# A change to a kernel

A Trainium2 kernel in raw Bass. Each change is traced through the code before it is run; then its result is given, and at the end why.

## The inputs

The reference program's inputs, by name, type and shape:

~~~text
x: float32 [8, 512, 512]
ctx_2048: float32 [8, 77, 1024]
mask_S_fk1: float32 [512]
mask_S_fk0: float32 [512]
L0_xattn_Wq: float32 [512, 1024]
L0_xattn_Wk: float32 [1024, 1024]
L0_xattn_Wv: float32 [1024, 1024]
L0_xattn_Wo: float32 [1024, 512]
L0_xattn_bo: float32 [512]
L0_xattn_token_indices_A: int32 [2]
L0_xattn_token_indices_B: int32 [2]
L1_xattn_wq: float32 [512, 512]
L1_xattn_wk: float32 [1024, 128]
L1_xattn_wv: float32 [1024, 128]
L1_xattn_wo: float32 [512, 512]
L1_xattn_norm_w: float32 [512]
L2_xattn_Wq: float32 [512, 1024]
L2_xattn_Wk: float32 [1024, 1024]
L2_xattn_Wv: float32 [1024, 1024]
L2_xattn_Wo: float32 [1024, 512]
L2_xattn_bo: float32 [512]
L2_xattn_token_indices_A: int32 [2]
L2_xattn_token_indices_B: int32 [2]
L3_xattn_wq: float32 [512, 512]
L3_xattn_wk: float32 [1024, 128]
L3_xattn_wv: float32 [1024, 128]
L3_xattn_wo: float32 [512, 512]
L3_xattn_norm_w: float32 [512]
~~~

## The kernel

This version passes the check below. Parts that the changes do not touch are left out, as marked.

~~~python
from contextlib import ExitStack
import concourse.bass as bass
from concourse import mybir
F32 = mybir.dt.float32
F32R = mybir.dt.float32r
I32 = mybir.dt.int32
ALU = mybir.AluOpType
ACT = mybir.ActivationFunctionType
AX_X = mybir.AxisListType.X
P = 128
B, TOK, D = 8, 512, 512
CTX, CW = 77, 1024
ROWS = B * CTX
KC = CW // P
XC = D // P
PAIRS = 2
GROUPS, GH = 4, 4
TILES = TOK // P
# ... lines 19 to 22 left out
BLK = 256
HALF = ROWS // 2
SUPPRESS, EPS = 20.0, 1e-5
VROWS = [min(P, ROWS - P * r) for r in range(-(-ROWS // P))]
class Kind:
    def __init__(self, name, heads_wide, kv_blocks, pieces, out_chunks):
# ... lines 29 to 31 left out
        self.pieces = pieces
        self.O = out_chunks
        self.DH = 128 * heads_wide // GH
        self.key_dmas = 2 if name == "A" else GH
def value_pieces(width, outs):
    blocks, pieces = [], []
    for n in range(3):
        for h in range(GH):
            lo, hi = max(h * CTX, n * CH), min((h + 1) * CTX, n * CH + CHUNK_ROWS[n])
            if lo < hi:
                key = (n, h * outs // GH)
                if key not in blocks:
                    blocks.append(key)
                pieces.append((h, lo - h * CTX, hi - h * CTX, blocks.index(key), lo - n * CH))
    return blocks, pieces
KIND_A = Kind("A", 2, *value_pieces(64, 2), 8)
KIND_B = Kind("B", 1, *value_pieces(32, 1), 4)
RING = 3
UNITS = B * GROUPS
# ... lines 51 to 57 stand in the diff
           ("wqA0", 1, 2, (36, 37, 38, 39)), ("wqA1", 1, 3, (40, 41, 42, 43)),
           ("woA0", 1, 0, (63, 64, 65, 65)), ("woA1", 1, 1, (67, 67, 68, 68)),
           ("wqB", 1, 2, (93, 93, 94, 94)), ("woB", 1, 3, (96, 97, 98, 99))]
PIECES = [(name, p, part, c, at[c]) for name, p, part, at in WEIGHTS for c in range(4)]
def kind(u):
    return KIND_B if u // UNITS % 2 else KIND_A
def part_of_queries(layer):
    return (0, 0, 2, 2)[layer]
def part_of_outputs(layer):
    return (2, 1, 0, 3)[layer]
class Plan:
    def __init__(self):
        queries = [("q", 0, m) for m in range(kind(0).Q)]
        acc = []
        for s in range(STEPS):
            if s + 1 < NU:
                queries += [("q", s + 1, m) for m in range(kind(s + 1).Q)]
            if self.stats_at(s) is not None:
                queries.append(("stats", self.stats_at(s)))
            if 0 <= s - 2 < NU:
                acc += [("pv", s - 2, m) for m in range(kind(s - 2).Q)]
            acc += [("proj", gb, m) for gb, m in self.projections(s)]
        self.q = {item: n for n, item in enumerate(queries)}
# ... lines 81 to 105 stand in the diff
        return gb % B + B * (gb // (2 * B))
    def batch_before(self, gb):
        return gb - 1 if gb % B else gb - B - 1
    def square_count(self, gb, k):
        return XC * self.b_batch(gb) + k + 1
    def sums_before(self, gb, k):
        return (XC - 1) * self.b_batch(gb) + max(k - 1, 0)
    def keys_count(self, u):
        return 16 * sum(kind(v).key_dmas for v in range(u % 2, u + 1, 2))
    def vals_count(self, u):
        return 16 * sum(len(kind(v).pieces) for v in range(u % 2, u + 1, 2))
# ... lines 117 to 120 left out
    def weights_ready(self, what, layer):
        names = {"q": ("wqA1", "wqB"), "o": ("woA1", "woB")}[what]
        found = [n for n, piece in enumerate(PIECES) if piece[1] == layer // 2 and piece[0] == names[layer % 2]]
        return found[-1] + 1 if found else 0
    def scaled_before(self, n):
        return sum(piece[0] == "wqB" for piece in PIECES[:n + 1])
    def part_free(self, n):
        def queried(u):
            return "q", self.q[("q", u, kind(u).Q - 1)] + 1
        def projected(layer):
            return "acc", self.acc[("proj", B * layer + B - 1, XC - 1)] + 1
        i, c = divmod(n, 4)
        if i < 2 or c:
            return None
        return {2: queried(UNITS - 3), 3: queried(UNITS - 1), 4: projected(0), 5: projected(0),
                6: queried(2 * UNITS - 1), 7: projected(1), 8: queried(3 * UNITS - 3), 9: queried(3 * UNITS - 1)}[i]
def three_passes(pe, out, weights, moving, start, stop):
# ... lines 138 to 146 stand in the diff
            return ctx.enter_context(nc.sbuf_tensor(name, shape, dt))
        self.w_s = sb("w_s", [P, 4, 2, PART], F32R)
        self.x_s = sb("x_s", [P, 2, 2, XC, TOK], F32R)
        self.ident = sb("ident", [P, P], F32)
        self.mean_w = sb("mean_w", [P, 1], F32)
        self.mhalf = sb("mhalf", [P, TILES], F32)
        self.mask_s = sb("mask_s", [P, TOK], F32R)
        self.hit_s = sb("hit_s", [P, PAIRS, SC], F32R)
        self.bo = sb("bo", [P, PAIRS, XC], F32)
        self.nw = sb("nw", [P, PAIRS, XC], F32)
def context_block(nc, lasting, ctxT, kvw, k_scr, v_scr, k1_scr, v1_scr, x_in, wqA, boA, normB, masks, tokens,
                  token_words):
    NJ = PAIRS * GROUPS + 1
    assert NJ == B + 1
    with ExitStack() as ctx:
        def sb(name, shape, dt):
            return ctx.enter_context(nc.sbuf_tensor(name, shape, dt))
        def sem(name):
            return ctx.enter_context(nc.semaphore(name))
# ... lines 166 to 170 left out
        banks = [ctx.enter_context(nc.psum_tensor(f"ctx_bank{i}", [P, 512], F32)) for i in range(8)]
        w_A, x_s, ident, mean_w, mhalf = lasting.w_s, lasting.x_s, lasting.ident, lasting.mean_w, lasting.mhalf
        mask_s, hit_s, bo, nw = lasting.mask_s, lasting.hit_s, lasting.bo, lasting.nw
        w_s = w_A[:, 2:4]
# ... lines 175 to 179 left out
        ctx_loaded = [sem(f"ctx_loaded{n}") for n in range(KC // 2)]
        first_loaded = [sem(f"first_loaded{n}") for n in range(KC // 2)]
        first_hi, first_lo = sem("first_hi"), sem("first_lo")
        w_loaded = [sem("kw_loaded"), sem("vw_loaded")]
        ctx_hi, ctx_lo = sem("ctx_hi"), sem("ctx_lo")
        w_hi, w_lo = [sem("kw_hi"), sem("vw_hi")], [sem("kw_lo"), sem("vw_lo")]
        k_mm, v_mm = sem("k_mm"), sem("v_mm")
        k_hi, k_lo, v_hi, v_lo = sem("k_hi"), sem("k_lo"), sem("v_hi"), sem("v_lo")
        k_stored, v_stored = sem("k_stored"), sem("v_stored")
        consts, cleared, setup_loaded, chain = map(sem, ("consts", "setup_cleared", "setup_loaded", "dve_chain"))
        late_loaded = [sem("x_first"), sem("wq_first"), sem("wq_second")]
        late_hi, late_lo = sem("late_hi"), sem("late_lo")
# ... lines 192 to 203 left out
        def _(sp):
# ... lines 205 to 216 left out
            for j in range(NJ):
                for slot in range(2):
# ... lines 219 to 224 left out
                    elif slot == 0:
# ... lines 226 to 252 left out
        def _(act):
            def split_weights(slot, j):
                if j:
                    act.wait_ge(w_loaded[slot], 16 * (j + slot))
                    if slot == 0:
                        act.wait_ge(k_mm, 4 * j)
                    else:
                        act.wait_ge(v_mm, NV * j)
                else:
                    act.wait_ge(w_loaded[slot], 16)
                act.activation(w_s[:, slot, 0], w_raw[:, slot], ACT.Copy).then_inc(w_hi[slot], 1)
# ... lines 264 to 279 left out
            for k in range(KC):
                if k % 2 == 0:
                    act.wait_ge(first_loaded[k // 2], 16)
                    act.activation(w_s[:, 0, 0, BLK * k:BLK * (k + 2)], w_raw[:, 0, BLK * k:BLK * (k + 2)], ACT.Copy).then_inc(first_hi, 1)
# ... lines 284 to 301 left out
        def _(dve):
            def split_weights(slot, j):
                dve.wait_ge(w_hi[slot], j + slot)
                dve.tensor_tensor(w_s[:, slot, 1], w_raw[:, slot], w_s[:, slot, 0].bitcast(F32), ALU.subtract)\
                   .then_inc(w_lo[slot], 1)
# ... lines 307 to 320 left out
            for k in range(KC):
                if k % 2 == 0:
                    dve.wait_ge(first_hi, k // 2 + 1)
                    dve.tensor_tensor(w_s[:, 0, 1, BLK * k:BLK * (k + 2)], w_raw[:, 0, BLK * k:BLK * (k + 2)],
                                      w_s[:, 0, 0, BLK * k:BLK * (k + 2)].bitcast(F32), ALU.subtract).then_inc(first_lo, 1)
# ... lines 326 to 373 left out
        def _(pool):
# ... lines 375 to 381 left out
            pool.affine_select(out=ident[:, :], in_=ident[:, :], compare_op=ALU.not_equal, fill=1.0, base=0,
                               pattern=[[-1, P]], channel_multiplier=1).then_inc(consts, 1)
            pool.iota(iota_t, [[1, CTX]], base=0, channel_multiplier=0,
                      allow_small_or_imprecise_dtypes=True).then_inc(consts, 1)
        @block.tensor
        def _(pe):
            def keys(n, k):
                m, h = n // 2, n % 2
                mm = three_passes(pe, banks[n][:, 0:HALF],
                                  [w_s[:, 0, s, BLK * k + m * P:BLK * k + m * P + P] for s in range(2)],
                                  [ctx_s[:, s, k, h * HALF:(h + 1) * HALF] for s in range(2)],
                                  k == 0, k == KC - 1)
                if k == KC - 1:
                    mm.then_inc(k_mm, 1)
            def values(r, j):
                if NV * j + r >= 4:
                    pe.wait_ge(v_lo, NV * j + (1 if r == 4 else 0))
                for k in range(KC):
                    mm = three_passes(pe, banks[4 + r % 4][0:VROWS[r], 0:BLK],
                                      [ctx_s[:, s, k, r * P:r * P + VROWS[r]] for s in range(2)],
                                      [w_s[:, 1, s, BLK * k:BLK * (k + 1)] for s in range(2)],
                                      k == 0, k == KC - 1)
                mm.then_inc(v_mm, 1)
# ... lines 405 to 420 left out
def attention_block(nc, lasting, x_in, stream, k_scr, v_scr, k1_scr, v1_scr, wqA, woA, wqB, woB):
    with ExitStack() as ctx:
        def sb(name, shape, dt):
            return ctx.enter_context(nc.sbuf_tensor(name, shape, dt))
        def sem(name):
            return ctx.enter_context(nc.semaphore(name))
        x_front = sb("x_front", [P, RING, TOK], F32)
        x_back = sb("x_back", [P, XC, TOK], F32)
        q_s = sb("q_s", [P, 2, 2, 2, TOK], F32R)
        prob = sb("prob", [P, 2, TILES, SC], F32)
        pT_s = sb("pT_s", [P, 3, 2, TOK], F32R)
        o_s = sb("o_s", [P, 2, 8, TOK], F32R)
# ... lines 433 to 440 left out
        ms = sb("ms", [P, 2, TILES], F32)
        rstd = sb("rstd", [P, 2, TILES], F32)
        w_s, x_s, ident, mean_w, mhalf = lasting.w_s, lasting.x_s, lasting.ident, lasting.mean_w, lasting.mhalf
# ... lines 444 to 446 left out
        q_bank = [bank("q_bank0"), bank("q_bank1")]
        s_bank = [bank("s_bank0"), bank("s_bank1")]
        t_bank = [bank("t_bank0"), bank("t_bank1")]
        acc_bank = [bank("acc_bank0"), bank("acc_bank1")]
        front_loaded = [sem(f"front_loaded{slot}") for slot in range(RING)]
        back_loaded = [sem(f"back_loaded{m}") for m in range(XC)]
        stored = [sem(f"stored{m}") for m in range(XC)]
        keys_loaded = [sem("keys_loaded0"), sem("keys_loaded1")]
        vals_loaded = [sem("vals_loaded0"), sem("vals_loaded1")]
        x_hi, x_lo, x_sq, x_power_sem = map(sem, ("x_hi", "x_lo", "x_sq", "x_power_sem"))
        q_mm, q_hi, q_out = map(sem, ("q_mm", "q_hi", "q_out"))
        s_mm, s_max, s_sub = map(sem, ("s_mm", "s_max", "s_sub"))
# ... lines 459 to 465 stand in the diff
        plan = Plan()
        def after(eng, semaphore, value):
            if value > 0:
                eng.wait_ge(semaphore, value)
# ... lines 470 to 475 stand in the diff
        @block.sync
        def _(sp):
            def load_front(gb, k):
                n = front(gb, k)
                if n >= RING:
                    before = divmod(n - RING, XC)
                    sp.wait_ge(x_lo, n - RING + 1)
                    if kind(GROUPS * (before[0] + 1)).name == "B":
                        sp.wait_ge(x_sq, plan.square_count(before[0] + 1, before[1]))
                src = x_in if gb < B else stream
                sp.dma_start(x_front[:, n % RING], src[gb % B][:, k]).then_inc(front_loaded[n % RING], 16)
            def load_back(gb, m):
                if gb:
                    sp.wait_ge(stored[m], 16 * gb)
                src = x_in if gb < B else stream
                sp.dma_start(x_back[:, m], src[gb % B][:, m]).then_inc(back_loaded[m], 16)
            def load_keys(u):
                g, slot, b, p = u % GROUPS, u % 2, u // GROUPS % B, u // (2 * UNITS)
                if u >= 2:
                    sp.wait_ge(s_mm, TILES * (u - 2) + TILES)
                after(sp, keys_zeroed, plan.keys_zeroed(u))
                if kind(u).name == "A":
# ... lines 498 to 507 left out
            def load_vals(u):
                g, slot, b, p, w = u % GROUPS, u % 2, u // GROUPS % B, u // (2 * UNITS), kind(u).DH
                if u >= 2:
                    sp.wait_ge(acc_mm, plan.acc[("pv", u - 2, kind(u - 2).Q - 1)] + 1)
                after(sp, vals_zeroed, plan.vals_zeroed(u))
                vals = vals_s[:, slot].bitcast(F32)
                for h, t0, t1, blk, row in kind(u).pieces:
                    src = (v_scr[4 * p + g, b, t0:t1, :, w * h:w * h + w] if kind(u).name == "A"
# ... lines 516 to 526 left out
            def store(gb, m):
                sp.wait_ge(acc_out, plan.acc[("proj", gb, m)] + 1)
                sp.dma_start(stream[gb % B][:, m], x_back[:, m]).then_inc(stored[m], 16)
# ... lines 530 to 532 left out
            load_weights(1)
            for k in range(RING):
                load_front(1, k)
            load_keys(1)
            sp.wait_ge(vals_zeroed, 2)
            load_vals(0)
            load_vals(1)
# ... lines 540 to 561 stand in the diff
        def _(pe):
            def scores(u, t):
                slot, out, tok = u % 2, s_bank[t % 2], slice(t * P, t * P + P)
                after(pe, s_sub, TILES * u + t - 1)
                if kind(u).name == "A":
                    pe.matmul(out[:, 0:SC], mask_s[:, tok], hit_s[:, u // (2 * UNITS)], start=True, stop=False)
                    yield
                    keys = keys_s[:, slot].rearrange("q (c h n) -> q c h n", c=2, h=2)
                    for c in range(2):
                        if t == 0:
                            pe.wait_ge(q_out, plan.q[("q", u, c)] + 1)
                            if c == 0:
                                pe.wait_ge(keys_loaded[slot], plan.keys_count(u))
                        cols = out[:, 2 * CTX * c:2 * CTX * (c + 1)]
                        pe.matmul(cols, q_s[:, slot, 0, c, tok], keys[:, c, 0], start=False, stop=False)
                        yield
                        pe.matmul(cols, q_s[:, slot, 0, c, tok], keys[:, c, 1], start=False, stop=False)
                        yield
                        mm = pe.matmul(cols, q_s[:, slot, 1, c, tok], keys[:, c, 0], start=False, stop=c == 1)
                        if c == 1:
                            mm.then_inc(s_mm, 1)
                        yield
                else:
                    if t == 0:
                        pe.wait_ge(q_out, plan.q[("q", u, 0)] + 1)
                        pe.wait_ge(keys_loaded[slot], plan.keys_count(u))
                    keys = keys_s[:, slot].rearrange("q (h n) -> q h n", h=2)
                    three_passes(pe, out[:, 0:SC], [q_s[:, slot, h, 0, tok] for h in range(2)],
                                 [keys[:, h] for h in range(2)], True, True).then_inc(s_mm, 1)
                    yield
            def queries(u):
                gb, base = u // GROUPS, part_of_queries(u // UNITS)
                if u % UNITS == 0:
                    after(pe, w_lo, plan.weights_ready("q", u // UNITS))
                for m in range(kind(u).Q):
                    item = plan.q[("q", u, m)]
                    after(pe, q_out, item - 1)
                    for k in range(XC):
                        if gb and u % GROUPS == 0 and m == 0:
                            pe.wait_ge(x_lo, front(gb, k) + 1)
                        if kind(u).name == "A":
                            g = u % GROUPS
                            col = 1024 * (g % 2) + 256 * k + m * P
                            w = [w_s[:, base + g // 2, h, col:col + P] for h in range(2)]
                        else:
                            col = 512 * k + u % GROUPS * P
                            w = [w_s[:, base, h, col:col + P] for h in range(2)]
                        out = q_bank[item % 2][:, :]
# ... lines 610 to 614 left out
                        mm = pe.matmul(out, w[1], x_now[0], start=False, stop=k == XC - 1)
                        if k == XC - 1:
                            mm.then_inc(q_mm, 1)
                        yield
            def turn(u, n):
# ... lines 620 to 623 left out
                for t in range(TILES):
                    mm = pe.transpose(t_bank[(3 * u + n) % 2][0:rows, t * P:t * P + P],
                                      prob[:, u % 2, t, CH * n:CH * n + rows], ident[:, :])
                mm.then_inc(t_mm, 1)
            def values(u):
                pe.wait_ge(vals_loaded[u % 2], plan.vals_count(u))
                for m in range(kind(u).Q):
                    item = plan.acc[("pv", u, m)]
                    after(pe, acc_out, item - 1)
                    out = acc_bank[item % 2][:, :]
                    mine = [i for i, (_, o) in enumerate(kind(u).blocks) if o == m]
                    for i in mine:
# ... lines 636 to 643 left out
                        mm = pe.matmul(out, v[1], pT_s[0:rows, n, 0], start=False, stop=i == mine[-1])
                        if i == mine[-1]:
                            mm.then_inc(acc_mm, 1)
                        yield
            def project(gb, m):
                u = GROUPS * gb
                last, base = u + GROUPS - 1, part_of_outputs(u // UNITS)
                item = plan.acc[("proj", gb, m)]
                after(pe, acc_out, item - 1)
                if gb % B == 0 and m == 0:
                    pe.wait_ge(w_lo, plan.weights_ready("o", u // UNITS))
                Q = kind(u).Q
                for k in range(kind(u).O):
                    if m == 0 and k >= kind(u).O - Q:
                        pe.wait_ge(acc_out, plan.acc[("pv", last, k - (kind(u).O - Q))] + 1)
                    w = [w_s[:, base + k // 4, h, 512 * (k % 4) + m * P:512 * (k % 4) + m * P + P] for h in range(2)]
                    mm = three_passes(pe, acc_bank[item % 2][:, :], w,
# ... lines 661 to 666 stand in the diff
                after(pe, q_out, item - 1)
                pe.wait_ge(x_power_sem, plan.sums_before(gb, XC))
                for t in range(TILES):
                    mm = pe.matmul(out[:, t:t + 1], x_power[:, t * P:t * P + P], mean_w[:, :],
                                   start=t == 0, stop=t == TILES - 1, skip_group_check=True)
                mm.then_inc(q_mm, 1)
            def run(work, n):
                for _ in range(n):
                    next(work, None)
            def beside(small, large, n):
                for i in range(7):
                    next(small, None)
                    run(large, n * (i + 1) // 7 - n * i // 7)
            run(queries(0), 24)
            for s in range(STEPS):
                q = queries(s + 1) if s + 1 < NU else iter(())
                v = values(s - 2) if 0 <= s - 2 < NU else iter(())
                a = s < NU and kind(s).name == "A"
                def turned(n):
                    if 0 <= s - 1 < NU:
                        turn(s - 1, n)
                if a:
                    half = 12 if kind(s + 1).name == "A" else 6
                    beside(scores(s, 0), q, half)
                    beside(scores(s, 1), q, half)
                    beside(scores(s, 2), v, 6)
                    turned(0)
                    beside(scores(s, 3), v, 6)
                    turned(1)
# ... lines 696 to 720 stand in the diff
                n = front(gb, k)
                act.wait_ge(front_loaded[n % RING], 16 * (n // RING + 1))
                if gb >= 2:
                    act.wait_ge(q_mm, plan.q[("q", GROUPS * gb - 5, kind(GROUPS * gb - 5).Q - 1)] + 1)
                act.activation(x_s[:, gb % 2, 0, k], x_front[:, n % RING], ACT.Copy).then_inc(x_hi, 1)
            def square_x(gb, k):
                n = front(gb, k)
                act.wait_ge(front_loaded[n % RING], 16 * (n // RING + 1))
                if k == 0:
                    if plan.b_batch(gb) >= 1:
                        act.wait_ge(q_mm, plan.q[("stats", plan.batch_before(gb))] + 1)
                    act.activation(x_power[:, :], x_front[:, n % RING], ACT.Square).then_inc(x_sq, 1)
                else:
                    after(act, x_power_sem, plan.sums_before(gb, k))
                    act.activation(xsq[:, :], x_front[:, n % RING], ACT.Square).then_inc(x_sq, 1)
            def exps(u, half):
                if kind(u).name == "A":
                    act.wait_ge(s_sub, TILES * u + 2 * half + 2)
# ... lines 739 to 741 left out
                gb = u // GROUPS
                if half == 0:
                    act.wait_ge(rstd_ready, plan.b_batch(gb) + 1)
                for t in range(2 * half, 2 * half + 2):
                    act.wait_ge(s_sub, TILES * u + t + 1)
                    e = act.activation(prob[:, u % 2, t], prob[:, u % 2, t], ACT.Exp, scale=rstd[:, gb % 2, t:t + 1])
                e.then_inc(p_exp, 1)
            def split_q(u):
                for m in range(kind(u).Q):
                    item = plan.q[("q", u, m)]
                    act.wait_ge(q_mm, item + 1)
                    if m == 0 and u >= 2:
                        act.wait_ge(s_mm, TILES * (u - 2) + TILES)
                    act.activation(q_s[:, u % 2, 0, m], q_bank[item % 2][:, :], ACT.Copy).then_inc(q_hi, 1)
# ... lines 756 to 760 left out
            def split_o(u, m):
                item = plan.acc[("pv", u, m)]
                act.wait_ge(acc_mm, item + 1)
                act.activation(o_s[:, 0, o_chunk(u, m)], acc_bank[item % 2][:, :], ACT.Copy).then_inc(o_hi, 1)
            def split_weights(n):
                name, _, part, c, _ = PIECES[n]
                free = plan.part_free(n)
                act.wait_ge(w_loaded[n % 2], 16 * (n // 2 + 1))
                if name == "wqB":
                    act.wait_ge(w_scaled, plan.scaled_before(n))
                if free:
                    act.wait_ge({"q": q_mm, "acc": acc_mm}[free[0]], free[1])
                act.activation(w_s[:, part, 0, QUARTER * c:QUARTER * (c + 1)], stage[:, n % 2], ACT.Copy).then_inc(w_hi, 1)
            for _ in split_q(0):
                pass
            for s in range(STEPS):
                q = split_q(s + 1) if s + 1 < NU else iter(())
                pv = kind(s - 2).Q if 0 <= s - 2 < NU else 0
                def turned(n):
# ... lines 780 to 818 stand in the diff
                slot = u % 2
                scored = s_bank[t % 2][:, 0:SC].rearrange("q (h n) -> q h n", h=GH)
                top = mx[:, slot, GH * t:GH * t + GH]
                dve.wait_ge(s_mm, TILES * u + t + 1)
                dve.tensor_reduce(top, scored, AX_X, ALU.max).then_inc(s_max, 1)
                if t == 0 and u >= 2:
                    dve.wait_ge(t_mm, 3 * (u - 2) + 3)
                dve.wait_ge(s_max, TILES * u + t + 1)
                dve.tensor_tensor(prob[:, slot, t].rearrange("q (h n) -> q h n", h=GH), scored,
                                  top.unsqueeze(2).broadcast_to([P, GH, CTX]), ALU.subtract).then_inc(s_sub, 1)
            def rest_q(u):
                for m in range(kind(u).Q):
                    item = plan.q[("q", u, m)]
                    dve.wait_ge(q_hi, plan.q_splits[("q", u, m)] + 1)
                    dve.tensor_tensor(q_s[:, u % 2, 1, m], q_bank[item % 2][:, :], q_s[:, u % 2, 0, m].bitcast(F32),
                                      ALU.subtract).then_inc(q_out, 1)
# ... lines 835 to 840 left out
            def rest_o(u, m):
                item, c = plan.acc[("pv", u, m)], o_chunk(u, m)
                dve.wait_ge(o_hi, plan.o_splits[("pv", u, m)] + 1)
                dve.tensor_tensor(o_s[:, 1, c], acc_bank[item % 2][:, :], o_s[:, 0, c].bitcast(F32), ALU.subtract)\
                   .then_inc(acc_out, 1)
            def denominators(u):
                slot = u % 2
                dve.wait_ge(p_exp, 2 * u + 2)
                dve.tensor_reduce(sums[:, slot], prob[:, slot].rearrange("q t (h n) -> q (t h) n", h=GH),
                                  AX_X, ALU.add).then_inc(p_sum, 1)
                dve.wait_ge(p_sum, u + 1)
                dve.reciprocal(rinv[:, slot], sums[:, slot]).then_inc(p_inv, 1)
            def mean_squares(gb):
                item = plan.q[("stats", gb)]
                dve.wait_ge(q_mm, item + 1)
                dve.tensor_scalar(ms[:, gb % 2], q_bank[item % 2][:, 0:TILES], EPS * KIND_B.DH, None, ALU.add)\
                   .then_inc(q_out, 1)
            def add_result(gb, m):
                item, p = plan.acc[("proj", gb, m)], gb // (2 * B)
                dve.wait_ge(acc_mm, item + 1)
                dve.wait_ge(back_loaded[m], 16 * (gb + 1))
                out, here = acc_bank[item % 2][:, :], x_back[:, m]
                if kind(GROUPS * gb).name == "A":
                    dve.scalar_tensor_tensor(out=here, in0=out, scalar=bo[:, p, m:m + 1], in1=here,
                                             op0=ALU.add, op1=ALU.add).then_inc(acc_out, 1)
                else:
                    dve.tensor_tensor(here, out, here, ALU.add).then_inc(acc_out, 1)
            for _ in rest_q(0):
                pass
            for s in range(STEPS):
                q = rest_q(s + 1) if s + 1 < NU else iter(())
                pv = kind(s - 2).Q if 0 <= s - 2 < NU else 0
                def turned(n):
                    if 0 <= s - 1 < NU:
# ... lines 875 to 880 stand in the diff
                    tile_scores(s, 2)
                    if pv == 2:
                        rest_o(s - 2, 0)
                    turned(0)
                    tile_scores(s, 3)
                    if pv:
                        rest_o(s - 2, pv - 1)
                    turned(1)
                    turned(2)
# ... lines 890 to 914 stand in the diff
                n = front(gb, k)
                pool.wait_ge(x_hi, n + 1)
                pool.tensor_tensor(x_s[:, gb % 2, 1, k], x_front[:, n % RING], x_s[:, gb % 2, 0, k].bitcast(F32),
                                   ALU.subtract).then_inc(x_lo, 1)
            def add_square(gb, k):
                pool.wait_ge(x_sq, plan.square_count(gb, k))
                after(pool, x_power_sem, plan.sums_before(gb, k))
                pool.tensor_tensor(x_power[:, :], x_power[:, :], xsq[:, :], ALU.add).then_inc(x_power_sem, 1)
# ... lines 923 to 927 left out
            def rest_weights(n):
                _, _, part, c, _ = PIECES[n]
                here = slice(QUARTER * c, QUARTER * (c + 1))
                pool.wait_ge(w_hi, n + 1)
                pool.tensor_tensor(w_s[:, part, 1, here], stage[:, n % 2], w_s[:, part, 0, here].bitcast(F32),
                                   ALU.subtract).then_inc(w_lo, 1)
            def normalise(u):
                slot = u % 2
                pool.wait_ge(p_inv, u + 1)
                view = prob[:, slot].rearrange("q t (h n) -> q (t h) n", h=GH)
                pool.tensor_tensor(view, view, rinv[:, slot].unsqueeze(2).broadcast_to([P, TILES * GH, CTX]),
                                   ALU.mult).then_inc(p_norm, 1)
            def root(gb):
                pool.wait_ge(q_out, plan.q[("stats", gb)] + 1)
                pool.tensor_tensor(rstd[:, gb % 2], ms[:, gb % 2], mhalf[:, :], ALU.pow).then_inc(rstd_ready, 1)
            for slot in range(2):
                pool.memset(keys_s[:, slot].bitcast(F32), 0.0).then_inc(keys_zeroed, 1)
# ... lines 945 to 950 stand in the diff
                if s < NU:
                    if s + 2 < NU and kind(s + 2) is not kind(s):
                        pool.wait_ge(s_mm, TILES * s + TILES)
                        pool.memset(keys_s[:, s % 2].bitcast(F32), 0.0).then_inc(keys_zeroed, 1)
# ... lines 955 to 968 stand in the diff
    def dram(name, shape, dt=F32, kind="ExternalInput"):
        return nc.dram_tensor(name, shape, dt, kind=kind).ap()
    x_in = dram("x_in", (B, P, XC, TOK))
    ctxT = dram("ctxT", (P, KC, ROWS))
    kvw = dram("kvw", (2 * PAIRS * GROUPS + 2, P, PART))
    wqA, woA = dram("wqA", (PAIRS, 2, P, 2048)), dram("woA", (PAIRS, 2, P, 2048))
    wqB, woB = dram("wqB", (PAIRS, P, 2048)), dram("woB", (PAIRS, P, 2048))
    boA, normB = dram("boA", (P, PAIRS, XC)), dram("normB", (P, PAIRS, XC))
    masks, tokens = dram("masks", (2, TOK)), dram("tokens", (1, 8 * words), I32)
    stream = dram("stream", (B, P, XC, TOK), kind="ExternalOutput")
    k_scr = dram("k_scr", (PAIRS * GROUPS, B, P, 2, 2, CTX), kind="Internal")
    v_scr = dram("v_scr", (PAIRS * GROUPS, ROWS, 2, BLK), kind="Internal")
    k1_scr = dram("k1_scr", (PAIRS, B, P, 2, CTX), kind="Internal")
    v1_scr = dram("v1_scr", (PAIRS, ROWS, 2, P), kind="Internal")
    with ExitStack() as ctx:
# ... lines 984 to 986 left out
        attention_block(nc, lasting, x_in, stream,
                        k_scr,
                        v_scr.rearrange("j (b t) s n -> j b t s n", b=B),
                        k1_scr,
                        v1_scr.rearrange("j (b t) s n -> j b t s n", b=B),
                        wqA, woA, wqB, woB)
def kernel(**inputs):
    import numpy as np
    import concourse.bacc as bacc
    from concourse.bass_utils import run_bass_kernel_spmd as run
# ... lines 997 to 1003 left out
    for l in ("L0", "L2"):
        k, v = blocks(arr(l + "_xattn_Wk")), blocks(arr(l + "_xattn_Wv"))
        for g in range(GROUPS):
# ... lines 1007 to 1010 left out
    A, BB = ("L0", "L2"), ("L1", "L3")
    halves = lambda w, c: np.stack([by_channel(m, c).reshape(P, 2, 2048).transpose(1, 0, 2) for m in w])
    by_unit = lambda m: by_channel(m, XC).reshape(P, XC, 2, 2, BLK).transpose(2, 0, 3, 1, 4).reshape(2, P, PART)
    tokens = np.concatenate([arr(f"{l}_xattn_token_indices_{w}") for l in A for w in "AB"])
    words = tokens.dtype.itemsize // 4
    maps = {
        "x_in": arr("x").transpose(0, 2, 1).reshape(B, XC, P, TOK).transpose(0, 2, 1, 3),
        "ctxT": by_channel(arr("ctx_2048").reshape(ROWS, CW).T, KC),
        "kvw": np.stack(kvw).reshape(-1, P, PART),
        "wqA": np.stack([by_unit(m) for m in two("Wq", A)]),
        "woA": halves(two("Wo", A), 8),
        "wqB": np.stack([by_channel(w, XC).reshape(P, 2048) for w in two("wq", BB)]),
        "woB": np.stack([by_channel(w, XC).reshape(P, 2048) for w in two("wo", BB)]),
        "boA": two("bo", A).reshape(PAIRS, XC, P).transpose(2, 0, 1),
        "normB": two("norm_w", BB).reshape(PAIRS, XC, P).transpose(2, 0, 1),
# ... lines 1026 to 1031 left out
    r = run(nc, [{n: np.ascontiguousarray(a) for n, a in maps.items()}], core_ids=[0])
    out = r.results[0]["stream"]
    return np.ascontiguousarray(out.transpose(0, 2, 1, 3).reshape(B, D, TOK).transpose(0, 2, 1))
~~~

## The check

Each version is built for the chip and then run in the instruction-level simulator with its race detector on. The run must end, and the outputs must be finite and agree with the reference within bounds. A version can fail by a data race, a semaphore race, a deadlock, NaN or inf, wrong values, a read of memory that it has not written, or a refusal by the build. The simulator fills memory that was never written with NaN and refuses most reads of bytes that still belong to an earlier tile. The race detector takes semaphore waits and drains, with what follows from them, as order. Queue order serves between TensorE's matmuls and transposes, except in the row-tile case below; on another engine it does not order a compute instruction's write after an earlier compute instruction's read, whatever the distance. It also counts as data races, when nothing orders them, two engines on one PSUM bank and 32-partition quadrant, reads included; two matmuls from different row tiles of one tiling mode into one bank and quadrant; and two Pool instructions in which different Q7 cores both read or both write the same 16 partitions, the cores being counted from each operand's start partition. A wait on an engine's compute instruction covers its earlier compute instructions. Most reads of SBUF or PSUM bytes last written under another tensor's name are refused, padding included.

## Change 1, to the kernel above

~~~diff
--- before.py
+++ after.py
@@ -51,7 +51,8 @@
 NU = 4 * UNITS
 BATCHES = 4 * B
 STEPS = NU + 2
-CHUNKS_AT = ((0,), (1, 2), (3,), ())
+SPLIT_AT = ((0, 1), (2, 3), (), ())
+SQUARE_AT = ((0, 1), (2,), (3,), ())
 QUARTER = PART // 4
 WEIGHTS = [("woA0", 0, 2, (0, 0, 1, 1)), ("woA1", 0, 3, (2, 2, 3, 3)),
            ("wqB", 0, 0, (29, 29, 30, 30)), ("woB", 0, 1, (32, 33, 34, 35)),
@@ -81,25 +82,31 @@
         self.acc = {item: n for n, item in enumerate(acc)}
         self.q_splits = {item: n for n, item in enumerate(i for i in queries if i[0] == "q")}
         self.o_splits = {item: n for n, item in enumerate(i for i in acc if i[0] == "pv")}
+    def late(self, s):
+        found = self.projections(s)
+        return found[-1:] if s < NU and kind(s).name == "B" else []
     def projections(self, s):
         found = []
-        for gb in range(max(0, s // GROUPS - 3), min(BATCHES, s // GROUPS + 1)):
+        for gb in range(max(0, s // GROUPS - 3), min(BATCHES - 1, s // GROUPS + 1)):
             layer, b = divmod(gb, B)
             for m in range(XC):
                 at = GROUPS * gb + 5
                 if layer % 2 and b < B - 1:
                     at += m
                 elif layer == 1:
-                    at += min(m, 2)
+                    at += m // 2
                 if at == s:
                     found.append((gb, m))
         return found
     def stats_at(self, s):
         gb = (s + 1) // GROUPS
         return gb if (s + 1) % GROUPS == 0 and gb < BATCHES and gb // B % 2 else None
-    def fresh(self, s):
+    def split(self, s):
         gb = s // GROUPS + 1
-        return [(gb, k) for k in CHUNKS_AT[s % GROUPS]] if gb < BATCHES else []
+        return [(gb, k) for k in SPLIT_AT[s % GROUPS]] if 1 <= gb < BATCHES else []
+    def squared(self, s):
+        gb = s // GROUPS + 1
+        return [(gb, k) for k in SQUARE_AT[s % GROUPS]] if 1 <= gb < BATCHES else []
     def pieces(self, s):
         return [n for n, piece in enumerate(PIECES) if piece[4] == s]
     def b_batch(self, gb):
@@ -138,9 +145,6 @@
     pe.matmul(out, weights[0], moving[0], start=start, stop=False)
     pe.matmul(out, weights[0], moving[1], start=False, stop=False)
     return pe.matmul(out, weights[1], moving[0], start=False, stop=stop)
-def wait_apart(eng, semaphore, value, seen):
-    eng.wait_ge(semaphore, value)
-    eng.sem_inc(seen, 1)
 class Lasting:
     def __init__(self, nc, ctx):
         def sb(name, shape, dt):
@@ -459,7 +463,7 @@
         p_exp, p_sum, p_inv, p_norm = map(sem, ("p_exp", "p_sum", "p_inv", "p_norm"))
         t_mm, t_hi, t_lo = map(sem, ("t_mm", "t_hi", "t_lo"))
         acc_mm, o_hi, acc_out = map(sem, ("acc_mm", "o_hi", "acc_out"))
-        rstd_ready = sem("rstd_ready")
+        rstd_ready, end_mm, end_out = sem("rstd_ready"), sem("end_mm"), sem("end_out")
         w_loaded = [sem("w_loaded0"), sem("w_loaded1")]
         w_scaled, w_hi, w_lo = map(sem, ("w_scaled", "w_hi", "w_lo"))
         keys_zeroed, vals_zeroed = sem("keys_zeroed"), sem("vals_zeroed")
@@ -470,6 +474,7 @@
         def o_chunk(u, m):
             b = u // GROUPS % B
             return u % GROUPS * 2 + m if kind(u).name == "A" else b % 2 * 4 + u % GROUPS
+        ends = [q_bank[0], q_bank[1], s_bank[0], s_bank[1]]
         def front(gb, k):
             return XC * (gb - 1) + k
         block = ctx.enter_context(nc.Block())
@@ -540,22 +545,25 @@
             for m in range(XC):
                 load_back(0, m)
             for s in range(STEPS):
-                for gb, k in plan.fresh(s - 1):
-                    n = front(gb, k) + RING
-                    if n // XC + 1 < BATCHES:
-                        load_front(n // XC + 1, n % XC)
                 for n in plan.pieces(s - 1):
                     if n + 2 < len(PIECES):
                         load_weights(n + 2)
-                for gb, m in plan.projections(s - 1):
-                    if gb + 1 < BATCHES:
-                        load_back(gb + 1, m)
                 if s + 2 < NU:
                     load_keys(s + 2)
                 if 2 <= s < NU:
                     load_vals(s)
+                for gb, k in plan.squared(s - 1):
+                    n = front(gb, k) + RING
+                    if n // XC + 1 < BATCHES:
+                        load_front(n // XC + 1, n % XC)
+                for gb, m in plan.projections(s - 1):
+                    if gb + 1 < BATCHES:
+                        load_back(gb + 1, m)
                 for gb, m in plan.projections(s):
                     store(gb, m)
+            for m in range(XC):
+                sp.wait_ge(end_out, m + 1)
+                sp.dma_start(stream[B - 1][:, m], x_back[:, m]).then_inc(stored[m], 16)
             for m in range(XC):
                 sp.wait_ge(stored[m], 16 * BATCHES)
         @block.tensor
@@ -661,6 +669,22 @@
                                       [o_s[:, h, o_chunk(u + k // Q, k % Q)] for h in range(2)],
                                       k == 0, k == kind(u).O - 1)
                 mm.then_inc(acc_mm, 1)
+            def finish(ks):
+                u = NU - GROUPS
+                base = part_of_outputs(3)
+                for k in ks:
+                    pe.wait_ge(acc_out, plan.acc[("pv", u + k, 0)] + 1)
+                    for m in range(XC):
+                        if k == 0:
+                            if m < 2:
+                                pe.wait_ge(q_out, len(plan.q))
+                            else:
+                                pe.wait_ge(s_sub, TILES * NU)
+                        w = [w_s[:, base, h, 512 * k + m * P:512 * k + m * P + P] for h in range(2)]
+                        mm = three_passes(pe, ends[m][:, :], w, [o_s[:, h, o_chunk(u + k, 0)] for h in range(2)],
+                                          k == 0, k == XC - 1)
+                        if k == XC - 1:
+                            mm.then_inc(end_mm, 1)
             def stats(gb):
                 item = plan.q[("stats", gb)]
                 out = q_bank[item % 2]
@@ -696,25 +720,37 @@
                     turned(2)
                     for gb, m in plan.projections(s):
                         project(gb, m)
-                else:
+                    if plan.stats_at(s) is not None:
+                        stats(plan.stats_at(s))
+                elif s < NU:
                     half = 12 if s + 1 < NU and kind(s + 1).name == "A" else 6
-                    if s < NU:
-                        run(scores(s, 0), 1)
-                        run(scores(s, 1), 1)
+                    run(scores(s, 0), 1)
+                    run(scores(s, 1), 1)
                     run(q, half)
-                    if s < NU:
-                        run(scores(s, 2), 1)
-                        run(scores(s, 3), 1)
-                    run(v, 6)
+                    run(scores(s, 2), 1)
+                    run(scores(s, 3), 1)
+                    run(v, 3)
                     turned(0)
                     run(q, half)
-                    run(v, 6)
+                    run(v, 9)
                     turned(1)
+                    if plan.stats_at(s) is not None:
+                        stats(plan.stats_at(s))
+                    turned(2)
                     for gb, m in plan.projections(s):
                         project(gb, m)
+                elif s == NU:
+                    run(v, 9)
+                    for gb, m in plan.projections(s):
+                        project(gb, m)
+                    finish((0, 1))
+                    turned(0)
+                    turned(1)
                     turned(2)
-                if plan.stats_at(s) is not None:
-                    stats(plan.stats_at(s))
+                    finish((2,))
+                else:
+                    run(v, 9)
+                    finish((3,))
         @block.scalar
         def _(act):
             def split_x(gb, k):
@@ -780,39 +816,41 @@
                     if 0 <= s - 1 < NU:
                         split_t(s - 1, n)
                 def fresh_x():
-                    for gb, k in plan.fresh(s):
+                    for gb, k in plan.split(s):
                         split_x(gb, k)
+                    for gb, k in plan.squared(s):
                         if kind(GROUPS * gb).name == "B":
                             square_x(gb, k)
+                def weights():
+                    for n in plan.pieces(s):
+                        split_weights(n)
                 if s < NU and kind(s).name == "A":
                     next(q, None)
                     next(q, None)
-                    fresh_x()
                     exps(s, 0)
                     if pv == 2:
                         split_o(s - 2, 0)
                     turned(0)
+                    weights()
                     if pv:
                         split_o(s - 2, pv - 1)
                     turned(1)
                     turned(2)
                     exps(s, 1)
+                    fresh_x()
                 else:
                     if s < NU:
                         exps(s, 0)
                         exps(s, 1)
-                    fresh_x()
-                    if pv == 2:
-                        split_o(s - 2, 0)
                     turned(0)
                     next(q, None)
                     next(q, None)
-                    if pv:
-                        split_o(s - 2, pv - 1)
+                    for m in range(pv):
+                        split_o(s - 2, m)
                     turned(1)
                     turned(2)
-                for n in plan.pieces(s):
-                    split_weights(n)
+                    fresh_x()
+                    weights()
         @block.vector
         def _(dve):
             def tile_scores(u, t):
@@ -875,6 +913,8 @@
                         rest_t(s - 1, n)
                 if s < NU and kind(s).name == "A":
                     tile_scores(s, 0)
+                    for gb, m in plan.late(s - 1):
+                        add_result(gb, m)
                     next(q, None)
                     tile_scores(s, 1)
                     next(q, None)
@@ -890,25 +930,32 @@
                     denominators(s)
                     for gb, m in plan.projections(s):
                         add_result(gb, m)
+                    if plan.stats_at(s) is not None:
+                        mean_squares(plan.stats_at(s))
                 else:
                     if s < NU:
                         for t in range(TILES):
                             tile_scores(s, t)
-                    if pv == 2:
-                        rest_o(s - 2, 0)
+                    for gb, m in plan.late(s - 1):
+                        add_result(gb, m)
                     turned(0)
+                    if s < NU:
+                        denominators(s)
                     next(q, None)
                     next(q, None)
-                    if pv:
-                        rest_o(s - 2, pv - 1)
-                    if s < NU:
-                        denominators(s)
+                    for m in range(pv):
+                        rest_o(s - 2, m)
                     turned(1)
+                    if plan.stats_at(s) is not None:
+                        mean_squares(plan.stats_at(s))
+                    turned(2)
                     for gb, m in plan.projections(s):
-                        add_result(gb, m)
-                    turned(2)
-                if plan.stats_at(s) is not None:
-                    mean_squares(plan.stats_at(s))
+                        if (gb, m) not in plan.late(s):
+                            add_result(gb, m)
+            for m in range(XC):
+                dve.wait_ge(end_mm, m + 1)
+                dve.wait_ge(back_loaded[m], 16 * BATCHES)
+                dve.tensor_tensor(x_back[:, m], ends[m][:, :], x_back[:, m], ALU.add).then_inc(end_out, 1)
         @block.gpsimd
         def _(pool):
             def rest_x(gb, k):
@@ -945,6 +992,10 @@
             for slot in range(2):
                 pool.memset(vals_s[:, slot].bitcast(F32), 0.0).then_inc(vals_zeroed, 1)
             for s in range(STEPS):
+                def weights():
+                    for n in plan.pieces(s):
+                        rest_weights(n)
+                a = s < NU and kind(s).name == "A"
                 for n in plan.pieces(s):
                     if PIECES[n][0] == "wqB":
                         scale_weights(n)
@@ -955,14 +1006,16 @@
                     if s >= 2 and kind(s) is not kind(s - 2):
                         pool.wait_ge(acc_mm, plan.acc[("pv", s - 2, kind(s - 2).Q - 1)] + 1)
                         pool.memset(vals_s[:, s % 2].bitcast(F32), 0.0).then_inc(vals_zeroed, 1)
-                for gb, k in plan.fresh(s):
+                    if a:
+                        weights()
+                    normalise(s)
+                for gb, k in plan.split(s):
                     rest_x(gb, k)
+                for gb, k in plan.squared(s):
                     if k and kind(GROUPS * gb).name == "B":
                         add_square(gb, k)
-                if s < NU:
-                    normalise(s)
-                for n in plan.pieces(s):
-                    rest_weights(n)
+                if not a:
+                    weights()
                 if plan.stats_at(s) is not None:
                     root(plan.stats_at(s))
 def build(nc, words):
~~~

### Trace

1. Hunks in order.
 - `CHUNKS_AT` becomes `SPLIT_AT` ((0,1),(2,3),(),()) and `SQUARE_AT` ((0,1),(2,),(3,),()).
 - `Plan`: adds `late`; `projections` leaves out batch 31; batch 15 uses `m // 2`; `fresh` becomes `split` and `squared`.
 - Helper `wait_apart` is deleted. Semaphores `end_mm`, `end_out` are new; `ends` names q_bank0/1 and s_bank0/1.
 - SP: weight, key and value loads come before front and back loads; four final stores are added.
 - PE: `finish`; new order of `v`, `turned`, `stats`, `project` in B steps; own branches for steps 128 and 129.
 - ACT: in A steps `fresh_x` goes last and weights earlier, in B steps `fresh_x` goes just before `weights`, and `split_o` after `q`.
 - DVE: late adds, earlier `denominators`, moved `mean_squares`, four final adds into x_back.
 - Pool: weights before `normalise` in A steps; `rest_x` after it.

2. Names. No printed line calls `wait_apart`, `fresh` or `CHUNKS_AT` any more. The left-out lines cannot be checked for them. Two more semaphores stay below the 256 on the core, of which some are reserved.

3. x_front ring. Chunk n=front(gb,k), slot n%3. Can ACT at step s≡1 (mod 4) get chunk (gb,3)? It sits in the slot of (gb,0), whose reload is issued by SP at s≡1 from `plan.squared(s - 1)`. First trip: SP step 1 loads n=3 and n=4, waiting `x_lo` >= 1 and 2, raised by Pool step 0. SP first passes `load_keys(3)` (s_mm 8, scores(1)) and, from s=2, `load_vals(s)` (pv(s-2), PE step s). ACT needs the chunk only in `fresh_x()` at the end of its step, and no PE work of that step needs it. Middle trip, gb=9: splits at 32 and 33, squares at 32, 33, 34; chunk (9,3) loads at SP 33, waiting `x_sq` for square (9,0), done by ACT 32. Square (9,3) at 34 precedes the reload at SP 35. Last: gb=31 splits at 120 and 121, queries(124) at step 123. No reload overtakes a square.

4. x_s and x_power. `split_x(gb)` waits q_mm of unit 4gb-5, queried at step 4gb-6; the split is at 4gb-4. After the first batch of a B layer, `square_x(gb,0)` waits stats(gb-1), PE step 4gb-5. At step 32 ACT runs squares 0 and 1 and Pool adds k=1; `sums_before(gb,1)` counts earlier batches only, so ACT does not wait on its own later work. Square k=2 needs one more add, made at Pool 32. PE's `stats` waits 3b+3, met at Pool step ≡2. Closed.

5. Late adds. For B steps `late(s)` holds the last projection, added in DVE step s+1. Does the count of `acc_out` stay in plan order? Step 34: `add_result(7,3)` runs after tile_scores, then `rest_o(32,0)`; plan order is proj(7,3), pv(32,0). In A step 64, late (14,2) runs after tile_scores(64,0), ahead of `rest_o(62,0)`. Order holds.
 Does SP hang? `store(gb, m)` at SP s now waits for DVE s+1, thus for scores(s+1). Their keys were issued at SP s-1. PE values(s-1) use values from SP s-1. Queries(s+2), when s+2≡0, need chunk 3, issued at SP s-1 and split at ACT s-1. PE's first pv item in s+1 waits `item - 1`, which does not include the late add. No cycle.

6. Projection steps. Batch 15: 65, 65, 66, 66. o_s chunks 4..7 are then read through step 66; A unit 66 writes chunks 4,5 at step 68. Units 64 and 65 write 0..3 at 66 and 67, while proj(14,3) read chunks 0..3 at step 64. woA1 pieces at 67 wait proj(15,3), PE step 66. load_back(15,3) goes out at SP 65, add at 66. Fine.

7. Weights. Pieces 10 and 11 (step 30) load at SP 30, after SP 29's stores of batch 6, added at DVE 29. Pool's scale at 30 and ACT's middle `weights()` wait for that. PE and DVE step 29 need nothing from Pool 30. In A steps Pool rests weights before `normalise(s)`; ACT issues the w_hi after turned(0), which needs only p_norm(s-1). ACT then goes on to `exps(s, 1)`. Pieces 30, 31 at 68 load first thing at SP 68. woB at part 3 waits queries(95). Closed.

8. PE order in B steps. values(B) has 3 blocks, values(A) 4; the last yield of each follows `v[1]`. With three yields a block, `run(v, 3)` plus `run(v, 9)` gives 12, enough for A units 30 and 31 at steps 32 and 33. Could split_t overwrite pT_s[n] early? Its wait is left out. With t_mm as the wait, turn(s-1,0) now comes after block n=0 alone, which is the only reader of pT 0 (in A key (0,0)); turn 1 comes after every block. A t_mm wait covers the earlier matmuls, since MATMULs complete in program order by the Trainium skill's TensorE page. With an acc_mm wait instead, PE reaches it without needing split_o: values(30,1) waits `item - 1`, excluding pv(30,0). Either form holds.

9. Matching of DVE and ACT in B steps. PE: turned(1), stats, turned(2), project. DVE: rest_o, turned(1), mean_squares, turned(2), adds. project(7,2) waits for the add of (7,0), which DVE reaches after turned(2), as PE has issued it. `denominators(s)` waits p_exp 2s+2, issued at the start of ACT's step. Its rinv write is behind `t_mm` of unit s-2, hence behind that unit's normalise.

10. Tail. Step 128: PE finishes values(126), then project(30,3), which waits for the late add (30,2), first in DVE 128. `finish((0, 1))`: pv(124), pv(125) are drained. Is a target bank still in use? q_bank waits `q_out` = len(plan.q): every query and stats item increments it once. s_bank waits `s_sub` >= 512, after the last reduce and subtract. Then turned(0..2) use t_bank; finish((2,)) waits pv(126), which DVE drains before turned(1). Step 129: values(127), finish((3,)) with stop and `end_mm` 1..4. Chunks o_s 4..7 are written by ACT and DVE under the waited acc_out. The four groups are in four banks, so one `start` clears no other group's bits.
 Accumulation over the gap: nothing else writes q_bank or s_bank. DVE reads ends[m] after end_mm m+1 while PE is in other banks.

11. Counts at the end. SP 126..129 issue load_back(31,0..3), each after `stored[m]` 496; `back_loaded` reaches 512 = 16*32. store covers gb 0..30 and the final DMA makes stored[m] 512, the final wait. Batch 31 is kind B, so no bias is right. The add has one PSUM and one SBUF input, legal on VectorE. No printed `("proj", 31, ...)` lookup remains. Negative steps: `split(-1)` is guarded by 1 <= gb, `projections(-1)` is empty.

12. Front and back reads of `stream`. load_front(gb,k) runs near step 4gb-7; stored[k] for gb-8 was waited by load_back(gb-7,k), issued by step 4gb-23 at the latest. Ordered.

13. Weighing. No printed line leads to a fault. The riskiest new access is `finish` writing q_bank and s_bank; `pe.wait_ge(q_out, len(plan.q))` and `pe.wait_ge(s_sub, TILES * NU)` close it. What remains is the left-out split_t wait and any left-out call of `wait_apart`. The forecast is a pass.

Verdict before the run: it passes the check (chance of passing: 85 in 100).

### Result

The version passed the check. It also gave the right result on a Trainium2 chip.

## Why change 1 passed

A near version deadlocked:

~~~text
DeadlockException: Deadlock detected!
simulate(): machine quiescent with 56 timeline(s) still parked — deadlock:
  core 0 I-11850: parked on SemWait { wait: SyncWait { sync_type: semaphore, id: 169, ant_name: Some("acc_out"), wait_mode: sem_ge_imm, wait_value: Some(162), wait_reg: None }, receive_overhead_ns: 29 }
  core 0 I-19548: parked on SemWait { wait: SyncWait { sync_type: semaphore, id: 167, ant_name: Some("acc_mm"), wait_mode: sem_ge_imm, wait_value: Some(164), wait_reg: None }, receive_overhead_ns: 8 }
~~~

From that version to this one:

~~~diff
--- before.py
+++ after.py
@@ -95,5 +95,5 @@
                     at += m
                 elif layer == 1:
-                    at += min(m, 2)
+                    at += m // 2
                 if at == s:
                     found.append((gb, m))
~~~

The tightest spot is the `woA1` load of the second pair. In A steps ACT now runs `weights()` before `split_o(s - 2, pv - 1)`. At step 67 its first piece waits `projected(1)`, because it overwrites part 1, which batch 15's projections read.

With `at += m // 2`, proj(15,2) and (15,3) are acc items 160 and 161, in step 66. ACT waits `acc_mm` >= 162. PE's item 161 needs only `acc_out` >= 160, covered by pv(64,1), item 159, which ACT splits in step 66. Nothing needed lies behind ACT's wait.

With `min(m, 2)`, proj(15,2) and (15,3) fall in step 67 as items 162 and 163, after pv(65,1), item 161. ACT then waits `acc_mm` >= 164. PE's item 163 waits `acc_out` >= 162, so it needs pv(65,1) drained. DVE's `rest_o` for it needs `split_o(65, 1)`, which stands behind ACT's wait. Both values are in the message. It names no engines, so PE for I-11850 and ACT for I-19548 are likely. DVE's add of (15,3) also waits for 164, but it stands behind `rest_o(65, 1)` in DVE's step 67, so DVE does not reach it.

The old kernel had `min(m, 2)` too, but its `split_weights` loop came last in the step, after both `split_o` calls. The deciding rule, from the code, is that a queue blocked in a wait cannot issue the later instruction that the wait depends on.

The trace in hindsight. The forecast was right. Step 6 decided it: "woA1 pieces at 67 wait proj(15,3), PE step 66" is the fact that the near version breaks, and it has the steps 65, 65, 66, 66 right. It neither counts the acc items nor sets the wait against the `split_o` behind it, so the closing is thin, and step 13 ranked `finish` as the riskiest place instead. Step 8 rested on the left-out `split_t` wait and step 2 on left-out lines; the pass settles the `wait_apart` doubt and shows no race or deadlock from `split_t`, whose wait stays unseen.

To carry over. When a blocking wait is moved earlier in an in-order queue, number the items it waits for and check that none of them needs an instruction now standing behind it on that queue, at every step that issues the wait, also where a layer boundary shifts the schedule.
